# A change to a kernel

A Trainium2 kernel in raw Bass. Each change is traced through the code before it is run; then its result is given, and at the end why.

## The inputs

From the reference program:

~~~python
kernel_name = 'mk_gnn_resnorm_d4_gnn_r32_76b927'
~~~

The reference program's inputs, by name, type and shape:

~~~text
x: float32 [3125, 128]
src: int32 [100000]
dst: int32 [100000]
L0_gnn_W: float32 [128, 128]
L0_gnn_b: float32 [128]
L0_gnn_gamma: float32 [128]
L0_gnn_beta: float32 [128]
L1_gnn_We1: float32 [128, 128]
L1_gnn_be1: float32 [128]
L1_gnn_ln_g: float32 [128]
L1_gnn_ln_b: float32 [128]
L1_gnn_We2: float32 [128, 128]
L1_gnn_be2: float32 [128]
L1_gnn_Wg1: float32 [128, 512]
L1_gnn_as1: float32 [2, 256]
L1_gnn_ad1: float32 [2, 256]
L1_gnn_bg1: float32 [512]
L1_gnn_Ws1: float32 [128, 512]
L1_gnn_bs1: float32 [512]
L1_gnn_Wg2: float32 [512, 256]
L1_gnn_as2: float32 [2, 128]
L1_gnn_ad2: float32 [2, 128]
L1_gnn_bg2: float32 [256]
L1_gnn_Ws2: float32 [512, 256]
L1_gnn_bs2: float32 [256]
L1_gnn_Wd1: float32 [256, 128]
L1_gnn_bd1: float32 [128]
L1_gnn_Wd2: float32 [128, 128]
L1_gnn_bd2: float32 [128]
L2_gnn_W: float32 [128, 128]
L2_gnn_b: float32 [128]
L3_gnn_W1: float32 [128, 128]
L3_gnn_b1: float32 [128]
L3_gnn_W2: float32 [128, 128]
L3_gnn_b2: float32 [128]
~~~

## The kernel

This version passes the check below. Parts that the changes do not touch are left out, as marked.

~~~python
from contextlib import ExitStack, contextmanager
import concourse.bass as bass
from concourse import mybir
F32 = mybir.dt.float32
BF16 = mybir.dt.bfloat16
F16 = mybir.dt.float16
I32 = mybir.dt.int32
U8 = mybir.dt.uint8
ALU = mybir.AluOpType
ACT = mybir.ActivationFunctionType
AX = mybir.AxisListType.X
P = 128
NODES = 3125
EDGES = 100000
CH = 128
TILES = -(-NODES // P)
PADDED = TILES * P
LAST = NODES - (TILES - 1) * P
BANK = 512
BANKS = -(-NODES // BANK)
# ... lines 21 to 27 stand in the diff
EPS = 1e-5
class Kept:
    pass
def bank_width(b):
    return BANK if b < BANKS - 1 else LASTBANK
def make_constants(nc, k):
    step = k.sem("constants_step")
# ... lines 35 to 61 stand in the diff
    full = EDGES // P - (GROUPS - 1) * P
    tail = EDGES % P
    with nc.Block() as block:
        @block.sync
        def _(sp):
            for rows, edges in ((k.dst_rows, k.dst), (k.src_rows, k.src)):
                sp.dma_start(rows[:, 0:GROUPS - 1, :],
                             edges[0:whole].rearrange("(g p e) -> p g e", p=P, e=P)).then_inc(loaded, 16)
                sp.dma_start(rows[0:full, GROUPS - 1, :],
                             edges[whole:whole + full * P].rearrange("(p e) -> p e", e=P)).then_inc(loaded, 16)
                sp.dma_start(rows[full:full + 1, GROUPS - 1, 0:tail],
                             edges[whole + full * P:EDGES].rearrange("(p e) -> p e", p=1)).then_inc(loaded, 16)
            sp.wait_ge(loaded, 6 * 16)
def make_edge_tables(nc, k):
    step = k.sem("tables_step")
    turned = k.sem("tables_turned")
    dve_done = k.sem("tables_values")
    dst_flat = k.dst_rowsf[:, :, :]
    big = 1.0e6
# ... lines 81 to 101 stand in the diff
                nc.vector.tensor_scalar(k.cand_lo[:, :, g], k.cand_lo[:, :, g], k.chunk_number[:, g:g + 1],
                                        None, ALU.add).then_inc(step, 1)
            dve.wait_ge(step, 2 + 2 * GROUPS)
            nc.vector.tensor_reduce(k.range_part[:, 0, :], k.cand_lo[:, :, :], AX, ALU.min)
# ... lines 106 to 113 stand in the diff
            nc.vector.scalar_tensor_tensor(k.hi[:, :], k.lo[:, :], 1.0, k.hi[:, :], ALU.add,
                                           ALU.max).then_inc(step, 1)
            dve.wait_ge(step, base + 4)
            nc.vector.tensor_tensor(k.take[:, :], k.hi[:, :], k.lo[:, :], ALU.subtract).then_inc(step, 1)
            dve.wait_ge(step, base + 5)
            nc.vector.tensor_scalar(k.take[:, :], k.take[:, :], 1.0 / STEP, (STEP - 1) / (2 * STEP),
                                    ALU.mult, ALU.add).then_inc(step, 1)
            dve.wait_ge(step, base + 6)
            nc.vector.tensor_scalar(k.take[:, :], k.take[:, :], ROUND, None, ALU.add).then_inc(step, 1)
# ... lines 123 to 290 stand in the diff
    return row[:, :].unsqueeze(1).broadcast_to([P, TILES, row.shape[1]])
def along(col, width=CH):
    return col[:, :].unsqueeze(2).broadcast_to([P, TILES, width])
def load_inputs(nc, k):
    loaded = k.sem("inputs_loaded")
    cleared = k.sem("x_pad_cleared")
    with nc.Block() as block:
        @block.vector
        def _(dve):
            nc.vector.memset(k.x[:, TILES - 1, :], 0.0).then_inc(cleared, 1)
        @block.sync
        def _(sp):
            n = 0
            for tile, source in k.loads:
                sp.dma_start(tile, source, allow_slow_non_contiguous=True).then_inc(loaded, 16)
                n += 1
            sp.dma_start(k.x[:, 0:TILES - 1, :],
                         k.x_dram[0:(TILES - 1) * P, :].rearrange("(t p) c -> p t c", p=P)).then_inc(loaded, 16)
# ... lines 309 to 314 stand in the diff
    with nc.Block() as block:
        @block.tensor
        def _(pe):
            for b in range(BANKS):
# ... lines 319 to 321 left out
                last.then_inc(turned, 1)
        @block.scalar
        def _(act):
            for b in range(0, BANKS, 2):
                act.wait_ge(turned, b + 1)
                n = len(tiles[b]) * P
                nc.scalar.copy(out[:, b * BANK:b * BANK + n], k.ps[:, b, 0:n])
        @block.vector
        def _(dve):
            for b in range(1, BANKS, 2):
                dve.wait_ge(turned, b + 1)
                n = len(tiles[b]) * P
                nc.vector.tensor_copy(out[:, b * BANK:b * BANK + n], k.ps[:, b, 0:n])
def times_weights(nc, k, name, sources, finish):
    ready = k.sem(f"{name}_ready")
# ... lines 337 to 346 left out
def layer_norm(nc, k, name, rows, out, gain=None, bias=None):
    step = k.sem(f"{name}_norm_step")
    rooted = k.sem(f"{name}_norm_rooted")
    scaled = k.sem(f"{name}_norm_scaled")
    with nc.Block() as block:
        @block.vector
        def _(dve):
# ... lines 354 to 369 left out
            if gain is not None:
                dve.wait_ge(scaled, 1)
                nc.vector.tensor_tensor(out[:, :, 0:CH], out[:, :, 0:CH], over_tiles(gain), ALU.mult).then_inc(scaled, 1)
# ... lines 373 to 375 left out
        def _(act):
            act.wait_ge(step, 3)
            nc.scalar.activation(k.std[:, :], k.var[:, :], ACT.Sqrt).then_inc(rooted, 1)
# ... lines 379 to 399 stand in the diff
    with nc.Block() as block:
        @block.vector
        def _(dve):
            n = 0
            source = rows
            if scale is not None:
                nc.vector.tensor_tensor(rest[:, :, :], rows[:, :, 0:CH], along(scale), ALU.mult).then_inc(step, 1)
                n += 1
                source = rest
                dve.wait_ge(step, n)
            for i in range(3):
                nc.vector.tensor_copy(k.parts[i][:, :, :], source[:, :, 0:CH]).then_inc(step, 1)
                n += 1
                dve.wait_ge(step, n)
                if i < 2:
# ... lines 415 to 418 left out
                    source = rest
def sum_over_edges(nc, k, name, loops):
# ... lines 421 to 423 left out
    wide = k.counts_cast
    def in_pairs(eng, body):
        with eng.Fori(0, TILES // 2) as h:
            body(h * 2 + 1, 1)
            body(h * 2 + 2, 0)
# ... lines 429 to 433 left out
    with nc.Block() as block:
        @block.gpsimd
        def _(pool):
            nc.gpsimd.memset(k.aggT[:, NODES:PADDED], 0.0)
            nc.gpsimd.memset(k.scrap[:, 0:1], 0.0).then_inc(cast_free, 2)
        def caster(eng, copy, mine):
            def body(t, parity):
# ... lines 441 to 463 left out
        def _(pe):
            def tile(t, parity, cast_count, first=False):
                pe.wait_ge(cast[parity], cast_count)
                for i in range(3):
                    for b in range(BANKS):
                        w = bank_width(b)
                        last = nc.tensor.matmul(
                            k.ps[:, b, 0:w], k.parts[i][:, bass.ds(t, 1), :].rearrange("p t c -> p (t c)"),
                            wide[:, parity, b * BANK:b * BANK + w], start=(first and i == 0), stop=True,
                            skip_group_check=not (first and i == 0))
# ... lines 474 to 478 left out
            if loops:
                for t in range(TILES):
                    w = P if t < TILES - 1 else LAST
                    for i in range(3):
                        last = nc.tensor.matmul(k.ps2[:, t * P:t * P + w], k.parts[i][:, t, :],
                                                k.ident16[:, 0:w], start=False, stop=True,
                                                skip_group_check=True)
# ... lines 486 to 491 left out
def gcn_batch_norm_layer(nc, k):
# ... lines 493 to 497 left out
        def _(pe):
            nc.tensor.transpose(k.ps[:, 7, 0:P], k.w_l0[:, :], k.ident[:, :]).then_inc(weights_ready, 1)
        @block.scalar
        def _(act):
            act.wait_ge(weights_ready, 1)
            nc.scalar.copy(k.w_l0t[:, :], k.ps[:, 7, 0:P])
    r = k.rows_a
    r_step = k.sem("l0_relu_step")
    def finish(block, ready):
        @block.vector
        def _(dve):
            def body(tiles):
                for t in tiles:
                    last = nc.vector.scalar_tensor_tensor(r[:, t, :], k.ps2[:, t * P:(t + 1) * P],
                                                          k.dinv[:, t:t + 1], k.b_l0[:, :], ALU.mult, ALU.add)
                last.then_inc(r_step, 1)
            to_psum_ready(dve, ready, body)
        @block.scalar
        def _(act):
            act.wait_ge(r_step, BANKS)
            nc.scalar.activation(r[:, :, :], r[:, :, :], ACT.Relu)
    times_weights(nc, k, "l0", [(k.aggT, k.w_l0t[:, :])], finish)
    total = k.sem("l0_bn_total")
    step = k.sem("l0_bn_step")
# ... lines 522 to 531 left out
        def _(pe):
            sum_nodes(0, r)
            pe.wait_ge(step, 3)
            sum_nodes(1, squared)
# ... lines 536 to 557 left out
        def _(act):
            act.wait_ge(step, 4)
            nc.scalar.activation(k.bn_a[:, :], k.bn_b[:, :], ACT.Sqrt).then_inc(rooted, 1)
    layer_norm(nc, k, "l0", r, k.x)
def add_bias_rows(nc, k, name, sources, bias, out, residual=None, relu=False):
    step = k.sem(f"{name}_bias_step")
    def finish(block, ready):
        @block.vector
        def _(dve):
            for b in range(BANKS):
                lo, hi = 4 * b, min(4 * b + 4, TILES)
# ... lines 569 to 579 left out
        def _(act):
            nc.scalar.activation(rows[:, :, :], rows[:, :, :], ACT.Relu)
def load_attention(nc, k, slot, source, destination):
    loaded = k.sem(f"attention_loaded_{k.layer}")
# ... lines 584 to 586 left out
        def _(sp):
            for i, v in enumerate((source, destination)):
                sp.dma_start(slot[:, i * n:(i + 1) * n],
                             v.rearrange("h c -> (h c)").partition_broadcast(P)).then_inc(loaded, 16)
            sp.wait_ge(loaded, 32)
    scrap = slot[:, 2 * n:2 * n + 2048]
# ... lines 593 to 604 left out
def scale_sources(nc, k):
    step = k.sem(f"scale_step_{k.layer}")
    turned = k.sem(f"scale_turned_{k.layer}")
# ... lines 608 to 645 left out
    turned = k.sem(f"max_turned_{tag}")
    step = k.sem(f"max_step_{tag}")
# ... lines 648 to 688 left out
        def _(pe):
            pe.wait_ge(scanned, TILES + 1)
            for t in range(TILES):
                last = nc.tensor.transpose(k.ps2[:, t * P:(t + 1) * P], best[:, t * P:(t + 1) * P], k.ident[:, :])
            last.then_inc(turned, 1)
        @block.scalar
        def _(act):
            act.wait_ge(step, 11)
            nc.scalar.activation(k.own[:, :], k.own[:, :], ACT.Exp)
# ... lines 698 to 717 left out
        def _(act):
            for b in range(0, BANKS, 2):
                w = bank_width(b)
                act.wait_ge(spread, b + 1)
                nc.scalar.copy(out[:, b * BANK:b * BANK + w], k.ps[:, b, 0:w])
# ... lines 723 to 735 left out
    turned = k.sem(f"att_turned_{tag}")
    turned_free = k.sem(f"att_turned_free_{tag}")
    row_ready = k.sem(f"att_row_{tag}")
    step = k.sem(f"att_step_{tag}")
# ... lines 740 to 750 left out
        def _(pool):
            nc.gpsimd.memset(k.scrap[:, 0:1], 0.0).then_inc(weight_free, RING)
            nc.gpsimd.memset(k.scrap[:, 1:2], 0.0).then_inc(turned_free, 2)
# ... lines 754 to 829 left out
def elu_banks(nc, k, name, outputs, biases):
    ready = k.sem(f"{name}_ready")
# ... lines 832 to 836 left out
    with nc.Block() as block:
# ... lines 838 to 849 left out
        def _(dve):
            def first(n):
# ... lines 852 to 880 left out
def first_attention(nc, k):
    S = k.slots
# ... lines 883 to 892 left out
        def _(pool):
            nc.gpsimd.memset(h_rows[:, :, CH], 1.0)
    turn_rows(nc, k, "e_h", h_rows, h_chan)
    k.layer = "a"
    vectors, scrap = load_attention(nc, k, S[5], k.as1, k.ad1)
# ... lines 898 to 901 left out
        def _(pe):
            for t in range(TILES):
                last = nc.tensor.matmul(k.ps[:, 0, t * 4:t * 4 + 4], h_chan[:, t * P:(t + 1) * P],
                                        k.att_vec[:, 0, :], start=True, stop=True)
            last.then_inc(terms_ready, 1)
        @block.vector
        def _(dve):
            dve.wait_ge(terms_ready, 1)
            nc.vector.tensor_copy(k.terms[:, :, :], k.ps[:, 0, 0:TILES * 4].rearrange("p (t i) -> p t i", i=4))
            nc.vector.tensor_tensor(k.bias_a[:, :], k.b_g1[:, :], k.b_s1[:, :], ALU.add)
            nc.vector.tensor_tensor(k.bias_b[:, :], k.b_g2[:, :], k.b_s2[:, :], ALU.add)
    with nc.Block() as block:
        @block.vector
        def _(dve):
            nc.vector.tensor_scalar(k.bias_a_low[:, :], k.bias_a[:, :], -0.1, None, ALU.add)
# ... lines 917 to 930 left out
def second_attention(nc, k, h_chan, gathered):
    S = k.slots
# ... lines 933 to 935 left out
        def _(pool):
            for rows in h2:
                nc.gpsimd.memset(rows[:, NODES:PADDED], 0.0)
# ... lines 939 to 945 left out
        def _(sp):
            sp.dma_start(k.x_park, k.x[:, :, :]).then_inc(parked, 16)
            sp.wait_ge(parked, 16)
    vectors, scrap = load_attention(nc, k, S[7], k.as2, k.ad2)
# ... lines 950 to 952 left out
    ready = k.sem("g2_ready")
# ... lines 954 to 973 left out
        def _(act):
            for t in range(0, TILES, 2):
                act.wait_ge(ready, t + 1)
                nc.scalar.copy(features[0][:, t, 0:CH], k.ps[:, t % 6, 0:CH])
                nc.scalar.copy(features[1][:, t, 0:CH], k.ps[:, t % 6, CH:2 * CH]).then_inc(act_copied, 1)
# ... lines 979 to 987 left out
        def _(pool):
            for f in features:
                nc.gpsimd.memset(f[:, :, CH], 1.0)
# ... lines 991 to 1011 left out
    for head in range(2):
# ... lines 1013 to 1020 left out
        step = k.sem(f"elu_b{head}_step")
        exped = k.sem(f"elu_b{head}_exp")
        y, g, low = skips[head], k.dst_one_row, S[5]
        with nc.Block() as block:
# ... lines 1025 to 1036 left out
            def _(act, low=low, step=step, exped=exped):
                act.wait_ge(step, 2)
                nc.scalar.activation(low[:, 0:NODES], low[:, 0:NODES], ACT.Exp).then_inc(exped, 1)
# ... lines 1040 to 1042 left out
    with nc.Block() as block:
# ... lines 1044 to 1052 left out
        def _(dve):
# ... lines 1054 to 1059 left out
            dve.wait_ge(d_step, BANKS)
            nc.vector.scalar_tensor_tensor(y1[:, 0:NODES], y1[:, 0:NODES], 0.1, y1[:, 0:NODES], ALU.mult, ALU.max)
    fetched = k.sem("x_fetched")
    with nc.Block() as block:
        @block.sync
        def _(sp):
            sp.dma_start(k.x[:, :, :], k.x_park).then_inc(fetched, 16)
# ... lines 1067 to 1080 stand in the diff
    turn_rows(nc, k, "l2_x", k.x, k.slots[6])
    step = k.sem("l2_step")
    add_bias_rows(nc, k, "l2_own", [(k.slots[6], k.w_l2[:, :])], k.b_l2[:, :], k.rows_a)
    def finish(block, ready):
        @block.vector
        def _(dve):
            def body(tiles):
# ... lines 1088 to 1093 left out
            dve.wait_ge(step, BANKS)
# ... lines 1095 to 1097 left out
def gcn_layer(nc, k):
    split_rows(nc, k, "l3a", k.x, k.dinv, k.rows_a)
    sum_over_edges(nc, k, "l3a", True)
    step = k.sem("l3_step")
    def finish_first(block, ready):
        @block.vector
        def _(dve):
            def body(tiles):
                for t in tiles:
                    last = nc.vector.scalar_tensor_tensor(k.rows_b[:, t, :], k.ps2[:, t * P:(t + 1) * P],
                                                          k.dinv[:, t:t + 1], k.b_l3a[:, :], ALU.mult, ALU.add)
                last.then_inc(step, 1)
            to_psum_ready(dve, ready, body)
        @block.scalar
        def _(act):
            act.wait_ge(step, BANKS)
            nc.scalar.activation(k.rows_b[:, :, :], k.rows_b[:, :, :], ACT.Relu)
# ... lines 1115 to 1117 left out
    def finish_second(block, ready):
        @block.vector
        def _(dve):
            def body(tiles):
# ... lines 1122 to 1125 left out
            for b in range(BANKS):
                dve.wait_ge(ready, b + 1)
                body(range(4 * b, min(4 * b + 4, TILES)))
            dve.wait_ge(step, 2 * BANKS)
# ... lines 1130 to 1132 left out
def store_output(nc, k):
    stored = k.sem("output_stored")
    with nc.Block() as block:
        @block.sync
        def _(sp):
            sp.dma_start(k.out[0:(TILES - 1) * P, :].rearrange("(t p) c -> p t c", p=P),
                         k.x[:, 0:TILES - 1, :]).then_inc(stored, 16)
            sp.dma_start(k.out[(TILES - 1) * P:NODES, :], k.x[0:LAST, TILES - 1, :]).then_inc(stored, 16)
            sp.wait_ge(stored, 32)
def place(nc, ctx, k):
    def sb(name, shape, dt=F32):
        return ctx.enter_context(nc.sbuf_tensor(name, shape, dt))
    k.countsT = sb("countsT", [P, TILES, PADDED], U8)
    arena = sb("arena", [P, 8 * SLOT])
    k.slots = [arena[:, i * SLOT:(i + 1) * SLOT] for i in range(8)]
# ... lines 1148 to 1154 stand in the diff
    k.scrap = sb("scrap", [P, 4])
    k.deg, k.deg1, k.degm = (sb("deg", [P, TILES]), sb("deg1", [P, TILES]), sb("degm", [P, TILES]))
    k.droot, k.inv_deg, k.dinv = (sb("droot", [P, TILES]), sb("inv_deg", [P, TILES]), sb("dinv", [P, TILES]))
# ... lines 1158 to 1164 stand in the diff
    k.extremes, k.extreme, k.lowest = sb("extremes", [P, 4]), sb("extreme", [P, 4]), sb("lowest", [P, 2])
    k.extreme_col, k.extreme_diag = sb("extreme_col", [4, 1]), sb("extreme_diag", [4, 4])
    k.spread, k.inv_spread = sb("spread", [P, 2]), sb("inv_spread", [P, 2])
# ... lines 1168 to 1179 left out
    S = k.slots
# ... lines 1181 to 1188 left out
    late = [S[2][:, half + 1 + n * CH:half + 1 + (n + 1) * CH] for n in range(6)]
    k.w_l2, k.w_l3a, k.w_l3b, k.b_l2, k.b_l3a, k.b_l3b = late
    first = [S[6][:, n * CH:(n + 1) * CH] for n in range(7)]
    k.w_l0, k.w_l0t, k.b_l0, k.gamma_l0, k.beta_l0, k.bn_a, k.bn_b = first
    k.ring = arena[:, 5 * SLOT:5 * SLOT + RING * 13 * P].rearrange("p (r d) -> p r d", r=RING)
    k.att_rows = arena[:, 5 * SLOT:5 * SLOT + 13 * (CH + 1)].rearrange("p (t c) -> p t c", c=CH + 1)
    def row(name):
        return i[name].partition_broadcast(P)
# ... lines 1197 to 1204 stand in the diff
        (k.b_s1[:, :], cols("L1_gnn_bs1")),
        (k.w_g2[:, :, :], i["L1_gnn_Wg2"].rearrange("(q p) o -> p q o", p=P)), (k.b_g2[:, :], cols("L1_gnn_bg2")),
        (k.w_s2[:, :, :], i["L1_gnn_Ws2"].rearrange("(q p) o -> p q o", p=P)), (k.b_s2[:, :], cols("L1_gnn_bs2")),
# ... lines 1208 to 1213 stand in the diff
    def take(n, dt=F32, rows=P):
        words = n if dt in (F32, I32) else -(-n // 2)
        view = arena[0:rows, at[0]:at[0] + words]
        at[0] += words
# ... lines 1218 to 1243 stand in the diff
    def sem(name):
        held.append(nc.alloc_semaphore(name=name))
        return held[-1]
    k.sem = sem
# ... lines 1248 to 1250 left out
def graph_layers(nc, inputs, out):
    with ExitStack() as ctx:
# ... lines 1253 to 1256 left out
        with own_semaphores(nc, k):
            load_inputs(nc, k)
            make_constants(nc, k)
# ... lines 1260 to 1274 stand in the diff
_L1 = ("We1 be1 ln_g ln_b We2 be2 Wg1 as1 ad1 bg1 Ws1 bs1 Wg2 as2 ad2 bg2 Ws2 bs2 Wd1 bd1 Wd2 bd2").split()
_INS = (["x", "src", "dst"] + [f"L0_gnn_{n}" for n in ("W", "b", "gamma", "beta")]
# ... lines 1277 to 1293 left out
~~~

## The check

Each version is built for the chip and then run in the instruction-level simulator with its race detector on. The run must end, and the outputs must be finite and agree with the reference within bounds. A version can fail by a data race, a semaphore race, a deadlock, NaN or inf, wrong values, a read of memory that it has not written, or a refusal by the build. The simulator fills memory that was never written with NaN and refuses most reads of bytes that still belong to an earlier tile.

## Change 1, to the kernel above

~~~diff
--- before.py
+++ after.py
@@ -21,7 +21,12 @@
 LASTBANK = NODES - (BANKS - 1) * BANK
 CHUNKS = -(-EDGES // P)
 GROUPS = -(-CHUNKS // P)
-SHIFT = NODES // 2
+WINDOW = 32
+WAYS = P // WINDOW
+WINDOWS = -(-NODES // WINDOW)
+SPAN = (TILES // WAYS) * P + LAST
+BLOCKS = -(-SPAN // P)
+KEY = 4096
 STEP = 4
 ROUND = float(2 ** 23)
 SLOT = TILES * (CH + 1)
@@ -35,27 +40,29 @@
     with nc.Block() as block:
         @block.gpsimd
         def _(pool):
-            nc.gpsimd.iota(k.node_number[:, :], [[1, PADDED]], base=-SHIFT, channel_multiplier=0,
-                           allow_small_or_imprecise_dtypes=True)
-            nc.gpsimd.iota(k.chunk_number[:, :], [[P, GROUPS]], base=0, channel_multiplier=1,
-                           allow_small_or_imprecise_dtypes=True)
-            nc.gpsimd.iota(k.tile_start[:, :], [[P, TILES]], base=-SHIFT, channel_multiplier=0,
-                           allow_small_or_imprecise_dtypes=True)
             nc.gpsimd.memset(k.ones[:, :], 1.0).then_inc(step, 1)
             pool.wait_ge(step, 1)
             nc.gpsimd.affine_select(out=k.ident[:, :], in_=k.ones[:, :], compare_op=ALU.is_equal, fill=0.0,
                                     base=0, pattern=[[-1, P]], channel_multiplier=1).then_inc(step, 1)
-            nc.gpsimd.affine_select(out=k.before[:, :], in_=k.ones[0:TILES, 0:TILES + 1], compare_op=ALU.is_gt,
-                                    fill=0.0, base=0, pattern=[[1, TILES + 1]], channel_multiplier=-1)
-            pool.wait_ge(step, 2)
-            nc.gpsimd.tensor_copy(k.ident16[:, :], k.ident[:, :])
+            nc.gpsimd.affine_select(out=k.before[:, :], in_=k.ones[0:WINDOWS, 0:WINDOWS + 1], compare_op=ALU.is_gt,
+                                    fill=0.0, base=0, pattern=[[1, WINDOWS + 1]], channel_multiplier=-1)
+            nc.gpsimd.iota(k.chunk_number[:, :], [[P, GROUPS]], base=0, channel_multiplier=1,
+                           allow_small_or_imprecise_dtypes=True)
+            nc.gpsimd.iota(k.window_start[:, :], [[WINDOW, WINDOWS]], base=0, channel_multiplier=0,
+                           allow_small_or_imprecise_dtypes=True)
+            nc.gpsimd.iota(k.place_number[:, :], [[1, SPAN + SPAN % 2]], base=0, channel_multiplier=0,
+                           allow_small_or_imprecise_dtypes=True)
+            nc.gpsimd.iota(k.row_key[:, :, :], [[KEY, WAYS], [1, WINDOWS * WINDOW]], base=0, channel_multiplier=0,
+                           allow_small_or_imprecise_dtypes=True)
         @block.vector
         def _(dve):
             nc.vector.memset(k.dst_rows[:, GROUPS - 1, :], 4 * P * P)
             nc.vector.memset(k.src_rows[:, GROUPS - 1, :], -1)
             nc.vector.memset(k.zeros16[:, :], 0.0)
             nc.vector.memset(k.zeros[:, :], 0.0)
-            nc.vector.memset(k.counts_row[:, NODES:PADDED], 0.0)
+            dve.wait_ge(step, 2)
+            nc.vector.tensor_copy(k.ident16[:, :], k.ident[:, :])
+            nc.vector.tensor_reduce(k.fold[:, :], k.ident[:, :].rearrange("p (q m) -> p m q", q=WAYS), AX, ALU.add)
 def load_edges(nc, k):
     loaded = k.sem("edges_loaded")
     whole = (GROUPS - 1) * P * P
@@ -81,21 +88,29 @@
     with nc.Block() as block:
         @block.vector
         def _(dve):
-            nc.vector.tensor_scalar(k.dst_rowsf[:, :, :], k.dst_rows[:, :, :], float(-SHIFT), None,
+            nc.vector.tensor_copy(k.dst_rowsf[:, :, :], k.dst_rows[:, :, :]).then_inc(dve_done, 1)
+            nc.vector.tensor_scalar(k.place_high[:, :, :], k.src_rows[:, :, :], 9, 7, ALU.arith_shift_right,
+                                    ALU.logical_shift_left).then_inc(dve_done, 1)
+            nc.vector.tensor_scalar(k.way[:, :, :], k.src_rows[:, :, :], 7, WAYS - 1, ALU.arith_shift_right,
+                                    ALU.bitwise_and).then_inc(dve_done, 1)
+            dve.wait_ge(dve_done, 3)
+            nc.vector.tensor_scalar(k.src_rows[:, :, :], k.src_rows[:, :, :], P - 1, None,
+                                    ALU.bitwise_and).then_inc(dve_done, 1)
+            nc.vector.scalar_tensor_tensor(k.key_rowsf[:, :, :], k.way[:, :, :], float(KEY), k.dst_rowsf[:, :, :],
+                                           ALU.mult, ALU.add).then_inc(dve_done, 1)
+            dve.wait_ge(dve_done, 5)
+            nc.vector.tensor_tensor(k.src_rowsf[:, :, :], k.src_rows[:, :, :], k.place_high[:, :, :],
                                     ALU.add).then_inc(dve_done, 1)
-            nc.vector.tensor_scalar(k.src_rowsf[:, :, :], k.src_rows[:, :, :], float(-SHIFT), None,
-                                    ALU.add).then_inc(dve_done, 1)
-            dve.wait_ge(dve_done, 2)
             nc.vector.tensor_reduce(k.chunk_max[:, :], dst_flat, AX, ALU.max)
             nc.vector.tensor_reduce(k.chunk_min[:, :], dst_flat, AX, ALU.min).then_inc(step, 1)
-            nc.vector.tensor_scalar(k.tile_end[:, :], k.tile_start[:, :], float(P), None, ALU.add)
+            nc.vector.tensor_scalar(k.window_end[:, :], k.window_start[:, :], float(WINDOW), None, ALU.add)
             nc.vector.tensor_scalar(k.chunk_next[:, :], k.chunk_number[:, :], 1.0, None,
                                     ALU.add).then_inc(step, 1)
             dve.wait_ge(step, 2)
             for g in range(GROUPS):
-                nc.vector.tensor_scalar(k.cand_lo[:, :, g], k.tile_start[:, :], k.chunk_max[:, g:g + 1], big,
+                nc.vector.tensor_scalar(k.cand_lo[:, :, g], k.window_start[:, :], k.chunk_max[:, g:g + 1], big,
                                         ALU.is_gt, ALU.mult).then_inc(step, 1)
-                nc.vector.tensor_scalar(k.cand_hi[:, :, g], k.tile_end[:, :], k.chunk_min[:, g:g + 1],
+                nc.vector.tensor_scalar(k.cand_hi[:, :, g], k.window_end[:, :], k.chunk_min[:, g:g + 1],
                                         k.chunk_next[:, g:g + 1], ALU.is_gt, ALU.mult)
             dve.wait_ge(step, 2 + GROUPS)
             for g in range(GROUPS):
@@ -106,8 +121,8 @@
             nc.vector.tensor_reduce(k.range_part[:, 1, :], k.cand_hi[:, :, :], AX, ALU.max).then_inc(step, 1)
             base = 3 + 2 * GROUPS
             dve.wait_ge(turned, 2)
-            nc.vector.tensor_reduce(k.lo[:, :], k.ps[0:TILES, 4, 0:P], AX, ALU.min).then_inc(step, 1)
-            nc.vector.tensor_reduce(k.hi[:, :], k.ps[0:TILES, 5, 0:P], AX, ALU.max).then_inc(step, 1)
+            nc.vector.tensor_reduce(k.lo[:, :], k.ps[0:WINDOWS, 4, 0:P], AX, ALU.min).then_inc(step, 1)
+            nc.vector.tensor_reduce(k.hi[:, :], k.ps[0:WINDOWS, 5, 0:P], AX, ALU.max).then_inc(step, 1)
             dve.wait_ge(step, base + 2)
             nc.vector.tensor_scalar(k.lo[:, :], k.lo[:, :], float(CHUNKS - 2), None, ALU.min).then_inc(step, 1)
             dve.wait_ge(step, base + 3)
@@ -123,168 +138,121 @@
             dve.wait_ge(step, base + 7)
             nc.vector.tensor_scalar(k.take[:, :], k.take[:, :], -ROUND, float(STEP), ALU.add, ALU.mult).then_inc(step, 1)
             dve.wait_ge(turned, 3)
-            nc.vector.tensor_copy(k.dst_cols[:, :], k.ps2[:, 0:GROUPS * P])
+            nc.vector.tensor_copy(k.key_cols[:, :], k.ps2[:, 0:GROUPS * P])
             nc.vector.tensor_copy(k.src_cols[:, :], k.ps2[:, 2 * BANK:2 * BANK + GROUPS * P])
             dve.wait_ge(turned, 4)
-            nc.vector.tensor_copy(k.table[:, 0:TILES + 1], k.ps[0:1, 6, 0:TILES + 1])
-            nc.vector.tensor_copy(k.lo_row[:, :], k.ps[0:1, 7, 0:TILES]).then_inc(step, 1)
+            nc.vector.tensor_copy(k.table[:, 0:WINDOWS + 1], k.ps[0:1, 6, 0:WINDOWS + 1])
+            nc.vector.tensor_copy(k.lo_row[:, :], k.ps[0:1, 7, 0:WINDOWS]).then_inc(step, 1)
             dve.wait_ge(step, base + 9)
-            nc.vector.tensor_tensor(k.table[:, TILES + 1:2 * TILES + 1], k.lo_row[:, :], k.ps[0:1, 6, 0:TILES],
+            nc.vector.tensor_tensor(k.table[:, WINDOWS + 1:2 * WINDOWS + 1], k.lo_row[:, :], k.ps[0:1, 6, 0:WINDOWS],
                                     ALU.subtract)
         @block.tensor
         def _(pe):
+            pe.wait_ge(dve_done, 6)
             pe.wait_ge(step, 3 + 2 * GROUPS)
             for i in range(2):
-                nc.tensor.transpose(k.ps[0:TILES, 4 + i, 0:P], k.range_part[:, i, :],
+                nc.tensor.transpose(k.ps[0:WINDOWS, 4 + i, 0:P], k.range_part[:, i, :],
                                     k.ident[:, :]).then_inc(turned, 1)
-            for table, start in ((k.dst_rowsf, 0), (k.src_rowsf, 2 * BANK)):
+            for table, start in ((k.key_rowsf, 0), (k.src_rowsf, 2 * BANK)):
                 for g in range(GROUPS):
                     last = nc.tensor.transpose(k.ps2[:, start + g * P:start + g * P + P], table[:, g, :],
                                                k.ident[:, :])
             last.then_inc(turned, 1)
             pe.wait_ge(step, 3 + 2 * GROUPS + 8)
-            nc.tensor.matmul(k.ps[0:1, 6, 0:TILES + 1], k.take[:, :], k.before[:, :], start=True, stop=True)
-            nc.tensor.matmul(k.ps[0:1, 7, 0:TILES], k.lo[:, :], k.ident[0:TILES, 0:TILES],
+            nc.tensor.matmul(k.ps[0:1, 6, 0:WINDOWS + 1], k.take[:, :], k.before[:, :], start=True, stop=True)
+            nc.tensor.matmul(k.ps[0:1, 7, 0:WINDOWS], k.lo[:, :], k.ident[0:WINDOWS, 0:WINDOWS],
                              start=True, stop=True).then_inc(turned, 1)
-SPLIT_BANK = BANKS // 2
-PART_BANKS = (range(0, SPLIT_BANK), range(SPLIT_BANK, BANKS))
-PART_START = (0, SPLIT_BANK * BANK)
-PART_END = (SPLIT_BANK * BANK, NODES)
 def build_counts(nc, k):
     onehot_ready = k.sem("onehot_ready")
     onehot_free = k.sem("onehot_free")
-    acc_free = k.sem("acc_free")
     rows_ready = k.sem("rows_ready")
-    rows_stored = [k.sem(f"rows_stored{i}") for i in range(2)]
-    def ranges(eng, j):
-        first = eng.value_load(k.table[0:1, bass.ds(j, 1)], min_val=0, max_val=TILES * (GROUPS * P))
-        end = eng.value_load(k.table[0:1, bass.ds(j + 1, 1)], min_val=0, max_val=TILES * (GROUPS * P))
+    turn_ready = k.sem("turn_ready")
+    turn_free = k.sem("turn_free")
+    most = WINDOWS * GROUPS * P
+    def ranges(eng, w):
+        first = eng.value_load(k.table[0:1, bass.ds(w, 1)], min_val=0, max_val=most)
+        end = eng.value_load(k.table[0:1, bass.ds(w + 1, 1)], min_val=0, max_val=most)
         return first, end
+    def turned(parity):
+        return k.ps[:, 4 + parity, :].bitcast(BF16)
     with nc.Block() as block:
         @block.gpsimd
         def _(pool):
             nc.gpsimd.memset(k.scrap[:, 0:1], 0.0).then_inc(onehot_free, STEP)
-            nc.gpsimd.memset(k.scrap[:, 1:2], 0.0).then_inc(acc_free, BANKS)
-            nc.gpsimd.memset(k.scrap[:, 2:3], 0.0).then_inc(rows_stored[0], 16)
-            nc.gpsimd.memset(k.scrap[:, 3:4], 0.0).then_inc(rows_stored[1], 16)
-        @block.vector
-        def _(dve):
-            with dve.Fori(0, TILES) as j:
-                first, end = ranges(dve, j)
-                shift = dve.value_load(k.table[0:1, bass.ds(j + (TILES + 1), 1)],
-                                       min_val=-TILES * GROUPS * P, max_val=GROUPS * P)
-                for part, taken in enumerate((first, end)):
-                    a, z = PART_START[part], PART_END[part]
-                    z += (z - a) % 2
-                    with dve.Fori(first, end, STEP) as u:
-                        for b in range(STEP):
-                            chunk = nc.s_assert_within(
-                                u + shift + b, 0, GROUPS * P - 1,
-                                skip_runtime_bounds_check_because="ranges end at the last chunk, rounded up to STEP")
-                            dve.wait_ge(onehot_free, u + taken + (b + 1))
-                            nc.vector.tensor_scalar(k.onehot_dst[:, b, :], k.node_number[:, bass.ds(j * P, P)],
-                                                    k.dst_cols[:, bass.ds(chunk, 1)], None, ALU.is_equal)
-                            nc.vector.tensor_scalar(k.onehot_src[:, b, 0:z - a], k.node_number[:, a:z],
-                                                    k.src_cols[:, bass.ds(chunk, 1)], None,
-                                                    ALU.is_equal).then_inc(onehot_ready, 1)
-        @block.tensor
-        def _(pe):
-            with pe.Fori(0, TILES) as j:
-                first, end = ranges(pe, j)
-                for part, taken in enumerate((first, end)):
-                    for b in PART_BANKS[part]:
-                        w = bank_width(b)
-                        pe.wait_ge(acc_free, j * BANKS + (b + 1))
-                        nc.tensor.matmul(k.ps[:, b, 0:w], k.zeros16[:, :], k.node_number[:, 0:w],
-                                         start=True, stop=True)
-                    with pe.Fori(first, end, STEP) as u:
-                        for i in range(STEP):
-                            pe.wait_ge(onehot_ready, u + taken + (i + 1))
-                            for b in PART_BANKS[part]:
-                                w = bank_width(b)
-                                at = b * BANK - PART_START[part]
-                                last = nc.tensor.matmul(k.ps[:, b, 0:w], k.onehot_dst[:, i, :],
-                                                        k.onehot_src[:, i, at:at + w],
-                                                        start=False, stop=True, skip_group_check=True)
-                            last.then_inc(onehot_free, 1)
-        @block.scalar
-        def _(act):
-            with act.Fori(0, TILES) as j:
-                first, end = ranges(act, j)
-                for part, taken in enumerate((first, end)):
-                    act.wait_ge(onehot_free, end + taken + STEP)
-                    act.wait_ge(rows_stored[part], j * 16 + 16)
-                    for b in PART_BANKS[part]:
-                        w = bank_width(b)
-                        nc.scalar.activation(k.counts_row[:, b * BANK:b * BANK + w], k.ps[:, b, 0:w], ACT.Copy,
-                                             accum_out=k.deg_part[:, bass.ds(j * BANKS + b, 1)]).then_inc(acc_free, 1)
-        @block.sync
-        def _(sp):
-            with sp.Fori(0, TILES) as j:
-                for part in range(2):
-                    a, z = PART_START[part], PART_END[part]
-                    z = z if part == 0 else PADDED
-                    sp.wait_ge(acc_free, j * BANKS + (BANKS + PART_BANKS[part][-1] + 1))
-                    sp.dma_start(k.counts_dram[bass.ds(j * P, P), a:z],
-                                 k.counts_row[:, a:z]).then_inc(rows_stored[part], 16)
-            for part in range(2):
-                sp.wait_ge(rows_stored[part], 16 * (TILES + 1))
-TURNS = [(q, min(8, TILES - q)) for q in range(0, TILES, 8)]
-TURNS_ACT = TURNS[0:2]
-TURNS_DVE = TURNS[2:4]
-def turn_counts(nc, k):
-    row_loaded = [k.sem(f"turn_row{i}_loaded") for i in range(2)]
-    act_ready = k.sem("turn_act_ready")
-    dve_ready = k.sem("turn_dve_ready")
-    act_free = k.sem("turn_act_free")
-    dve_free = k.sem("turn_dve_free")
-    def banks(parity, n):
-        return k.ps[:, 4 * parity + n, :].bitcast(BF16)
-    with nc.Block() as block:
-        @block.gpsimd
-        def _(pool):
-            nc.gpsimd.memset(k.scrap[:, 0:1], 0.0).then_inc(act_free, 4)
-            nc.gpsimd.memset(k.scrap[:, 1:2], 0.0).then_inc(dve_free, 4)
-        def in_pairs(eng, body):
-            with eng.Fori(0, TILES - 1, 2) as j:
-                body(j, 0)
-                body(j + 1, 1)
-            body(TILES - 1, 0)
-        @block.sync
-        def _(sp):
-            def load(j, parity):
-                sp.wait_ge(dve_free, j * 2 + 2)
-                sp.dma_start(k.turn_rows[:, parity, :], k.counts_dram[bass.ds(j * P, P), :]).then_inc(
-                    row_loaded[parity], 16)
-            in_pairs(sp, load)
-        @block.tensor
-        def _(pe):
-            def turn(j, parity):
-                pe.wait_ge(row_loaded[parity], (j - parity) * 8 + 16)
-                for n, (q, m) in enumerate(TURNS):
-                    if n < 2:
-                        pe.wait_ge(act_free, j * 2 + (n + 1))
-                    else:
-                        pe.wait_ge(dve_free, j * 2 + (n - 1))
-                    for i in range(m):
-                        last = nc.tensor.transpose(banks(parity, n)[:, i * P:(i + 1) * P],
-                                                   k.turn_rows[:, parity, (q + i) * P:(q + i + 1) * P],
-                                                   k.ident16[:, :])
-                    last.then_inc(act_ready if n < 2 else dve_ready, 1)
-            in_pairs(pe, turn)
-        def copy_out(eng, copy, turns, first, ready, free):
-            def body(j, parity):
-                for n, (q, m) in enumerate(turns):
-                    eng.wait_ge(ready, j * 2 + (n + 1))
-                    copy(k.countsT[:, q:q + m, bass.ds(j * P, P)],
-                         banks(parity, first + n)[:, 0:m * P].rearrange("p (t d) -> p t d", d=P)).then_inc(free, 1)
-            in_pairs(eng, body)
-        @block.scalar
-        def _(act):
-            copy_out(act, nc.scalar.copy, TURNS_ACT, 0, act_ready, act_free)
-        @block.vector
-        def _(dve):
-            copy_out(dve, nc.vector.tensor_copy, TURNS_DVE, 2, dve_ready, dve_free)
+            nc.gpsimd.memset(k.scrap[:, 1:2], 0.0).then_inc(rows_ready, 2)
+            nc.gpsimd.memset(k.counts_row[:, :, SPAN:BLOCKS * P], 0.0).then_inc(turn_ready, 2)
+            nc.gpsimd.memset(k.scrap[:, 2:3], 0.0).then_inc(turn_free, 2)
+        @block.vector
+        def _(dve):
+            with dve.Fori(0, WINDOWS) as w:
+                first, end = ranges(dve, w)
+                shift = dve.value_load(k.table[0:1, bass.ds(w + (WINDOWS + 1), 1)], min_val=-most,
+                                       max_val=GROUPS * P)
+                with dve.Fori(first, end, STEP) as u:
+                    for b in range(STEP):
+                        chunk = nc.s_assert_within(
+                            u + shift + b, 0, GROUPS * P - 1,
+                            skip_runtime_bounds_check_because="ranges end at the last chunk, rounded up to STEP")
+                        dve.wait_ge(onehot_free, u + (b + 1))
+                        nc.vector.tensor_scalar(
+                            k.onehot_key[:, b, :].rearrange("p (q d) -> p q d", q=WAYS),
+                            k.row_key[:, :, bass.ds(w * WINDOW, WINDOW)], k.key_cols[:, bass.ds(chunk, 1)], None,
+                            ALU.is_equal)
+                        nc.vector.tensor_scalar(k.onehot_place[:, b, :], k.place_number[:, :],
+                                                k.src_cols[:, bass.ds(chunk, 1)], None,
+                                                ALU.is_equal).then_inc(onehot_ready, 1)
+        @block.tensor
+        def _(pe):
+            def accumulate(w, parity):
+                first, end = ranges(pe, w)
+                banks = [(k.ps[:, 2 * parity, :], 0, BANK), (k.ps[:, 2 * parity + 1, 0:SPAN - BANK], BANK, SPAN)]
+                pe.wait_ge(rows_ready, w + 1)
+                for bank, a, z in banks:
+                    nc.tensor.matmul(bank, k.zeros16[:, :], k.place_number[:, a:z], start=True, stop=True)
+                with pe.Fori(first, end, STEP) as u:
+                    for i in range(STEP):
+                        pe.wait_ge(onehot_ready, u + (i + 1))
+                        for bank, a, z in banks:
+                            last = nc.tensor.matmul(bank, k.onehot_key[:, i, :], k.onehot_place[:, i, a:z],
+                                                    start=False, stop=True, skip_group_check=True)
+                        last.then_inc(onehot_free, 1)
+            def turn(w, parity):
+                pe.wait_ge(rows_ready, w + 3)
+                pe.wait_ge(turn_free, w + 1)
+                for i in range(BLOCKS):
+                    last = nc.tensor.transpose(turned(parity)[:, i * P:(i + 1) * P],
+                                               k.counts_row[:, parity, i * P:(i + 1) * P], k.ident16[:, :])
+                last.then_inc(turn_ready, 1)
+            accumulate(0, 0)
+            with pe.Fori(0, (WINDOWS - 2) // 2) as h:
+                for i in range(2):
+                    accumulate(h * 2 + (i + 1), 1 - i)
+                    turn(h * 2 + i, i)
+            accumulate(WINDOWS - 1, 1)
+            turn(WINDOWS - 2, 0)
+            turn(WINDOWS - 1, 1)
+        @block.scalar
+        def _(act):
+            def copy_rows(w, parity):
+                first, end = ranges(act, w)
+                act.wait_ge(onehot_free, end + STEP)
+                act.wait_ge(turn_ready, w + 1)
+                nc.scalar.activation(k.counts_row[:, parity, 0:SPAN],
+                                     k.ps2[:, 2 * parity * BANK:2 * parity * BANK + SPAN], ACT.Copy,
+                                     accum_out=k.row_sums[:, bass.ds(w, 1)]).then_inc(rows_ready, 1)
+            def write_turned(w, parity):
+                act.wait_ge(turn_ready, w + 3)
+                nc.scalar.activation(k.countsT[:, :, bass.ds(w * WINDOW, WINDOW)],
+                                     turned(parity)[:, 0:TILES * WINDOW].rearrange("p (t d) -> p t d", d=WINDOW),
+                                     ACT.Copy).then_inc(turn_free, 1)
+            copy_rows(0, 0)
+            with act.Fori(0, (WINDOWS - 2) // 2) as h:
+                for i in range(2):
+                    copy_rows(h * 2 + (i + 1), 1 - i)
+                    write_turned(h * 2 + i, i)
+            copy_rows(WINDOWS - 1, 1)
+            write_turned(WINDOWS - 2, 0)
+            write_turned(WINDOWS - 1, 1)
 def node_rows(slot, width=CH):
     return slot[:, 0:TILES * width].rearrange("p (t c) -> p t c", c=width)
 def over_tiles(row):
@@ -309,6 +277,14 @@
             sp.wait_ge(cleared, 1)
             sp.dma_start(k.x[0:LAST, TILES - 1, :], k.x_dram[(TILES - 1) * P:NODES, :]).then_inc(loaded, 16)
             sp.wait_ge(loaded, 16 * (n + 2))
+def load_weights(nc, k, name, loads):
+    loaded = k.sem(f"{name}_loaded")
+    with nc.Block() as block:
+        @block.sync
+        def _(sp):
+            for tile, source in loads:
+                sp.dma_start(tile, source).then_inc(loaded, 16)
+            sp.wait_ge(loaded, 16 * len(loads))
 def turn_rows(nc, k, name, rows, out, padded=True):
     turned = k.sem(f"{name}_turned")
     tiles = [range(4 * b, min(4 * b + 4, TILES)) for b in range(BANKS)]
@@ -379,21 +355,35 @@
 def degrees(nc, k):
     step = k.sem("degree_step")
     rooted = k.sem("degree_rooted")
-    with nc.Block() as block:
-        @block.vector
-        def _(dve):
-            nc.vector.tensor_reduce(k.deg[:, :], k.deg_part[:, :].rearrange("p (t b) -> p t b", b=BANKS),
-                                    AX, ALU.add).then_inc(step, 1)
-            dve.wait_ge(step, 1)
+    folded = k.sem("degree_folded")
+    per_tile = P // WINDOW
+    with nc.Block() as block:
+        @block.tensor
+        def _(pe):
+            for j in range(per_tile):
+                n = len(range(j, WINDOWS, per_tile))
+                last = nc.tensor.matmul(k.ps[j * WINDOW:(j + 1) * WINDOW, 0, 0:n], k.fold[:, :],
+                                        k.row_sums[:, j:WINDOWS:per_tile], start=True, stop=True)
+            last.then_inc(folded, 1)
+        @block.vector
+        def _(dve):
+            nc.vector.memset(k.deg[:, :], 0.0).then_inc(step, 1)
+            dve.wait_ge(folded, 1)
+            for j in range(per_tile):
+                n = len(range(j, WINDOWS, per_tile))
+                rows = slice(j * WINDOW, (j + 1) * WINDOW)
+                last = nc.vector.tensor_copy(k.deg[rows, 0:n], k.ps[rows, 0, 0:n])
+            last.then_inc(step, 1)
+            dve.wait_ge(step, 2)
             nc.vector.tensor_scalar(k.deg1[:, :], k.deg[:, :], 1.0, None, ALU.add).then_inc(step, 1)
             nc.vector.tensor_scalar(k.degm[:, :], k.deg[:, :], 1.0, None, ALU.max).then_inc(step, 1)
-            dve.wait_ge(step, 3)
+            dve.wait_ge(step, 4)
             nc.vector.reciprocal(k.inv_deg[:, :], k.degm[:, :])
             dve.wait_ge(rooted, 1)
             nc.vector.reciprocal(k.dinv[:, :], k.droot[:, :])
         @block.scalar
         def _(act):
-            act.wait_ge(step, 2)
+            act.wait_ge(step, 3)
             nc.scalar.activation(k.droot[:, :], k.deg1[:, :], ACT.Sqrt).then_inc(rooted, 1)
 def split_rows(nc, k, name, rows, scale, rest):
     step = k.sem(f"{name}_split")
@@ -1067,14 +1057,6 @@
             sp.wait_ge(fetched, 16)
     add_bias_rows(nc, k, "e_out", [(y1, k.w_d2[:, :])], k.b_d2[:, :], k.rows_a, residual=k.x)
     layer_norm(nc, k, "e_out", k.rows_a, k.x)
-def load_late_weights(nc, k):
-    loaded = k.sem("late_loaded")
-    with nc.Block() as block:
-        @block.sync
-        def _(sp):
-            for tile, source in k.late_loads:
-                sp.dma_start(tile, source).then_inc(loaded, 16)
-            sp.wait_ge(loaded, 16 * len(k.late_loads))
 def mean_layer(nc, k):
     split_rows(nc, k, "l2", k.x, None, k.rows_a)
     sum_over_edges(nc, k, "l2", False)
@@ -1148,7 +1130,6 @@
     k.psum = ctx.enter_context(nc.psum_tensor("ps", [P, 8, BANK], F32))
     k.ps = k.psum
     k.ps2 = k.psum[:, :, :].rearrange("p b c -> p (b c)")
-    k.counts_dram = nc.dram_tensor("counts_rows", (PADDED, PADDED), BF16, kind="Internal").ap()
     k.x_park = nc.dram_tensor("x_park", (P, TILES, CH), F32, kind="Internal").ap()
     k.ident, k.ones, k.zeros = sb("ident", [P, P]), sb("ones", [P, P]), sb("zeros", [P, P])
     k.ident16 = sb("ident16", [P, P], BF16)
@@ -1158,7 +1139,7 @@
     k.var, k.std, k.rstd = (sb("var", [P, TILES]), sb("std", [P, TILES]), sb("rstd", [P, TILES]))
     k.node_max, k.dst_one, k.dst_small = (sb("node_max", [P, TILES]), sb("dst_one", [P, TILES]), sb("dst_small", [P, TILES]))
     k.own, k.own_small, k.att_inv = (sb("own", [P, TILES]), sb("own_small", [P, TILES]), sb("att_inv", [P, TILES]))
-    k.deg_part = sb("deg_part", [P, TILES * BANKS])
+    k.row_sums, k.fold = sb("row_sums", [P, WINDOWS]), sb("fold", [P, WINDOW])
     k.stats, k.moments = sb("stats", [P, TILES, 6]), sb("moments", [P, TILES, 2])
     k.terms = sb("terms", [P, TILES, 4])
     k.src_small, k.src_unit = sb("src_small", [P, TILES, 2]), sb("src_unit", [P, TILES, 2])
@@ -1197,8 +1178,6 @@
     def cols(name):
         return i[name].rearrange("(o p) -> p o", p=P)
     k.loads = [
-        (k.w_l0, i["L0_gnn_W"]), (k.b_l0, row("L0_gnn_b")), (k.gamma_l0, row("L0_gnn_gamma")),
-        (k.beta_l0, row("L0_gnn_beta")),
         (k.w_e1[:, :], i["L1_gnn_We1"]), (k.b_e1[:, :], row("L1_gnn_be1")), (k.ln_g[:, :], row("L1_gnn_ln_g")),
         (k.ln_b[:, :], row("L1_gnn_ln_b")), (k.w_e2[:, :], i["L1_gnn_We2"]), (k.b_e2[:, :], row("L1_gnn_be2")),
         (k.w_g1[:, :], i["L1_gnn_Wg1"]), (k.b_g1[:, :], cols("L1_gnn_bg1")), (k.w_s1[:, :], i["L1_gnn_Ws1"]),
@@ -1208,6 +1187,8 @@
         (k.w_d1[:, :, :], i["L1_gnn_Wd1"].rearrange("(q p) o -> p q o", p=P)), (k.b_d1[:, :], cols("L1_gnn_bd1")),
         (k.w_d2[:, :], i["L1_gnn_Wd2"]), (k.b_d2[:, :], row("L1_gnn_bd2")),
     ]
+    k.first_loads = [(k.w_l0, i["L0_gnn_W"]), (k.b_l0, row("L0_gnn_b")), (k.gamma_l0, row("L0_gnn_gamma")),
+                     (k.beta_l0, row("L0_gnn_beta"))]
     k.late_loads = [(k.w_l2, i["L2_gnn_W"]), (k.w_l3a, i["L3_gnn_W1"]), (k.w_l3b, i["L3_gnn_W2"]),
                     (k.b_l2, row("L2_gnn_b")), (k.b_l3a, row("L3_gnn_b1")), (k.b_l3b, row("L3_gnn_b2"))]
     at = [SLOT]
@@ -1218,26 +1199,32 @@
         return view if dt == F32 else view.bitcast(dt)
     def groups(view):
         return view.rearrange("p (g e) -> p g e", e=P)
+    rows = at[0]
     k.dst_rows, k.src_rows = groups(take(GROUPS * P, I32)), groups(take(GROUPS * P, I32))
-    k.dst_rowsf, k.src_rowsf = groups(take(GROUPS * P)), groups(take(GROUPS * P))
-    k.dst_cols, k.src_cols = take(GROUPS * P), take(GROUPS * P)
-    k.node_number = take(PADDED, F16)
-    k.zeros16, k.counts_row = take(P, BF16), take(PADDED, BF16)
-    k.onehot_dst = take(STEP * P, BF16).rearrange("p (b e) -> p b e", b=STEP)
-    wide = PART_END[1] - PART_START[1] + 1
-    wide += -wide % 4
-    k.onehot_src = take(STEP * wide, BF16).rearrange("p (b e) -> p b e", b=STEP)
-    k.turn_rows = take(2 * PADDED, BF16).rearrange("p (b e) -> p b e", b=2)
-    k.cand_lo = take(GROUPS * TILES).rearrange("p (t g) -> p t g", g=GROUPS)
-    k.cand_hi = take(GROUPS * TILES).rearrange("p (t g) -> p t g", g=GROUPS)
-    k.range_part = take(2 * TILES).rearrange("p (i t) -> p i t", i=2)
+    k.dst_rowsf = groups(take(GROUPS * P))
+    k.way, k.place_high = groups(take(GROUPS * P, I32)), groups(take(GROUPS * P, I32))
+    k.key_rowsf, k.src_rowsf = k.way.bitcast(F32), k.place_high.bitcast(F32)
+    k.cand_lo = take(GROUPS * WINDOWS).rearrange("p (t g) -> p t g", g=GROUPS)
+    k.cand_hi = take(GROUPS * WINDOWS).rearrange("p (t g) -> p t g", g=GROUPS)
+    end = at[0]
+    at[0] = rows
+    even = SPAN + SPAN % 2
+    k.onehot_key = take(STEP * P, BF16).rearrange("p (b e) -> p b e", b=STEP)
+    k.onehot_place = take(STEP * even, BF16).rearrange("p (b e) -> p b e", b=STEP)
+    k.counts_row = take(2 * BLOCKS * P, BF16).rearrange("p (b e) -> p b e", b=2)
+    assert at[0] <= end
+    at[0] = end
+    k.key_cols, k.src_cols = take(GROUPS * P), take(GROUPS * P)
+    k.place_number, k.zeros16 = take(even, F16), take(P, BF16)
+    k.row_key = take(WAYS * WINDOWS * WINDOW).rearrange("p (q d) -> p q d", q=WAYS)
+    k.range_part = take(2 * WINDOWS).rearrange("p (i t) -> p i t", i=2)
     k.chunk_number, k.chunk_next = take(GROUPS), take(GROUPS)
     k.chunk_max, k.chunk_min = take(GROUPS), take(GROUPS)
-    k.tile_start, k.tile_end = take(TILES), take(TILES)
-    k.lo, k.hi, k.take = take(1, rows=TILES), take(1, rows=TILES), take(1, rows=TILES)
-    k.before = take(TILES + 1, rows=TILES)
-    k.table, k.lo_row = take(2 * TILES + 1, I32, 1), take(TILES, rows=1)
-    assert at[0] <= 6 * SLOT, at[0]
+    k.window_start, k.window_end = take(WINDOWS), take(WINDOWS)
+    k.lo, k.hi, k.take = take(1, rows=WINDOWS), take(1, rows=WINDOWS), take(1, rows=WINDOWS)
+    k.before = take(WINDOWS + 1, rows=WINDOWS)
+    k.table, k.lo_row = take(2 * WINDOWS + 1, I32, 1), take(WINDOWS, rows=1)
+    assert at[0] <= 8 * SLOT
 @contextmanager
 def own_semaphores(nc, k):
     held = []
@@ -1260,15 +1247,15 @@
             load_edges(nc, k)
             make_edge_tables(nc, k)
             build_counts(nc, k)
-            turn_counts(nc, k)
             degrees(nc, k)
+            load_weights(nc, k, "first", k.first_loads)
             gcn_batch_norm_layer(nc, k)
         with own_semaphores(nc, k):
             chan, gathered = first_attention(nc, k)
         with own_semaphores(nc, k):
             second_attention(nc, k, chan, gathered)
         with own_semaphores(nc, k):
-            load_late_weights(nc, k)
+            load_weights(nc, k, "late", k.late_loads)
             mean_layer(nc, k)
             gcn_layer(nc, k)
             store_output(nc, k)
~~~

### Trace

1. The diff, hunk by hunk.
 - Constants: `SHIFT` goes. New values are `WINDOW`=32, `WAYS`=4, `WINDOWS`=98, `SPAN`=6·128+53=821, `BLOCKS`=7, `KEY`=4096.
 - `make_constants`: new iotas `window_start`, `place_number`, `row_key`. `ident16` moves to DVE; `fold` is new there.
 - `make_edge_tables`: integer shifts give `way` and `place_high`, then `key_rowsf` and `src_rowsf`. Tables widen from 25 to 98.
 - `build_counts`: rewritten over PSUM banks 0-3 and 4-5 with semaphores `rows_ready`, `turn_ready`, `turn_free`. `turn_counts` and its DRAM buffer go.
 - `load_weights` is new and replaces `load_late_weights`. `degrees` folds `row_sums` with PE.
 - `place`: arena views are overlaid and the assert becomes `8 * SLOT`. The L0 weights are loaded after `degrees`.

2. Constants. DVE runs `dve.wait_ge(step, 2)` before reading `k.ident`; step 2 is the increment on the `affine_select` that writes it. `before` keeps j>p on [98,99] and reads `ones` after `pool.wait_ge(step, 1)`. `fold[p,m]` sums `ident[p, 32q+m]`, which is 1 where p%32=m. `place_number` reaches 821 in fp16, which holds it exactly. `row_key` defaults to F32 with a maximum of 3·4096+3135=15423, also exact.

3. Index arithmetic. Source 3124: 3124>>9=6, so the high part is 768; 3124>>7=24 gives way 0; 3124&127=52; the place is 820, below 821. Source 511 gives way 3, place 127. Padding -1: the arithmetic shift gives -1, the left shift gives -128, and -128+127=-1, so no place matches. Its key is 65536+12288, which matches no row. Does in-place masking of `src_rows` overtake its readers? `dve.wait_ge(dve_done, 3)` comes first. `key_rowsf` overlays `way` element for element, after the same wait; `src_rowsf` overlays `place_high` after wait 5. Six increments are made, and PE waits for 6.

4. Tables. GROUPS is 7. `range_part[:, i, :]` [128,98] transposes to [98,128] in banks 4 and 5. `take` [98,1] against `before` [98,99] gives 99 prefix values. Shifts stand at 99..196 of 197 entries, and the code reads `w + (WINDOWS + 1)`: 99 for w=0, 196 for w=97. A width of one chunk gives 0.25+0.375=0.625, rounded to 1, so four chunks: no window is empty. With lo at most 780, chunks past 781 are sentinel rows, and they lie below 896. The key transposes fill columns 0..895 (banks 0-1), the source ones 1024..1919 (banks 2-3).

5. The one-hot ring. DVE waits `onehot_free` ≥ u+b+1, with 4 credited. At u=0, b=0 it needs 1. At u=4, b=0 it needs 5, which means chunk 0 has been consumed. PE waits `onehot_ready` ≥ u+i+1. The increment sits on the second matmul, and the Trainium skill's TensorE page states that matmuls start and complete in program order, so both reads of the slot are over.

6. Accumulate and copy. `rows_ready` starts with 2 from Pool. accumulate(0) needs 1, accumulate(1) needs 2, and accumulate(2) needs 3, hence copy_rows(0) finished with banks 0-1. accumulate(97) needs 98, which is 2+96 copies, including window 95 of the same parity. Can ACT's increment stand in for Pool's? copy_rows(0) waits for `end` consumed chunks (`end + STEP` with the 4 credited), which PE supplies only after Pool's rows_ready increment. No.

7. Turn. turn(0) needs `rows_ready` 3 and `turn_free` 1; turn(2) needs `turn_free` 3, so write_turned(0) is done. copy_rows(2) needs `turn_ready` 3, so turn(0) has read parity 0. write_turned(97) needs `turn_ready` 100 = 2+98. Pool zeroes columns 821..895 with the `turn_ready` increment, ACT passes that wait before its own increment, and PE follows ACT: the pad is ordered transitively. The loop runs h=0..47, ending in accumulate(96), turn(95); the tail handles 97, 96, 97.

8. Deadlock question. PE runs acc0, acc1, turn0, acc2, turn1; ACT runs copy0, copy1, write0, copy2, write1. turn0 waits for copy0, which needs only acc0. copy2 needs acc2 and turn0, both ahead of turn1. No cycle appears.

9. Layout. Block i puts place p on partition p, and column 128i+32q+d=32(4i+q)+d, so `(t d)` of 800 columns is the source tile by destination. Seven blocks take 896·2=1792 bytes of one bank. bf16 runs are even and aligned, as the PSUM rule wants. ACT's 821-column read spans two banks; the Trainium skill's advanced page permits multi-bank reads. PE is then in the other pair or in banks 4-5.

10. `countsT` columns: windows reach 3136, while the old code filled 3200. Does anything read 3136..3199? The printed matmuls use `bank_width(b)` and stop at 3125. The caster, scan and attention reads are left out, so this stays a residual risk. U8 cannot carry NaN, and those columns concern only padding destinations.

11. `degrees`. Window j+4t maps to partition 32j+d and column t; counts are 25, 25, 24, 24. Outputs start at 0/32/64/96, legal column tiles, in separate quadrants. `deg` is zeroed first. The memset and copies are both DVE writes to `deg` with no wait on `step` 1 between them: can the copy land first? ScalarE/VectorE queues are strict FIFO by the PSUM page, and the vector page says the next op does not start until the pipe empties, apart from instructions not held; the copies also sit behind a PE matmul. Write after write in that queue is the thin spot, since the stale cases measured there are reads. Steps then count memset 1, copy 2, deg1 3, degm 4, and the waits at 2, 3 and 4 match.

12. Arena words: 3225+5852=9077 (overlay 2796 of 5852); +1792, +475, +12544=23888; +196+28+196+3+99+197+98=24705, below 25800. The overlaid views are written only in a later block. This now enters S[6] and S[7]. `k.w_l0` and its neighbours in S[6] are loaded after `degrees`. No printed line places an early load in S[7]; lines 1181 to 1188 are left out. `row_sums` plus `fold` is 130 words against 175 removed.

13. Weighing. Indices, semaphores, banks and space close. The riskiest new access is PE's read of `counts_row` with its zeroed pad, closed by `act.wait_ge(turn_ready, w + 1)` before ACT's `rows_ready` increment. What remains are unseen reads of `countsT` past 3136, unseen tenants of S[7], and the `deg` memset order. The forecast is a pass.

Verdict before the run: it passes the check (chance of passing: 71 in 100).

### Result

The version failed with a data race.

~~~text
RaceCondition: Single-core race (core 0)
WRITE(deg) without proper synchronization with prior op WRITE(deg) which is DVE instruction #2174, but this WRITE is only synchronized with DVE instructions through #2173.
Prior Instruction I-833 : DVE Memset out=[dt.float32@deg_set:[[25, 128], [1, 25]]] mode=Const constant=0  update:S[degree_step]++1
Current Instruction I-835 : DVE TensorCopy wait:S[degree_folded]>=1 out=[dt.float32@deg_set:[[25, 32], [1, 25]]] in=[dt.float32@ps_set:[[4096, 32], [1, 25]]] 
~~~

## Trying a fix

Step 11 named this thin spot. The prior write, DVE #2174 (I-833), is the `deg` memset; the `tensor_copy` I-835 waits only for `degree_folded`, so it is synchronized through #2173. A wait on the memset's own `degree_step` increment supplies the missing order.

~~~diff
--- before.py
+++ after.py
@@ -369,4 +369,5 @@
         def _(dve):
             nc.vector.memset(k.deg[:, :], 0.0).then_inc(step, 1)
+            dve.wait_ge(step, 1)
             dve.wait_ge(folded, 1)
             for j in range(per_tile):
~~~

The memset raises `degree_step` to 1, and all four copies into `deg` now follow that count. No increment is added, so the waits at 2, 3 and 4 keep their meaning, and the awaited memset stands ahead in the same queue, so no deadlock arises. The copies write disjoint partitions. A fault hidden behind this one may remain: reads of `countsT` past column 3136, or a left-out tenant of S[7]. A pass is likely. Chance of passing: 84 in 100.

The patched version passed the check.

The pass confirms that a wait on the memset's own increment removes the reported race, and that the waits at 2, 3 and 4 still hold; the patched version was not run on a chip. The patch cures the fault and keeps the whole change: PE's fold matmuls may still run beside the clear. The forecast's doubts, `countsT` past 3136 and S[7], produced no failure in this check.

## Why change 1 failed

The message shows the rule that was broken: two VectorE writes of the same bytes need a wait or an explicit drain between them that covers the first one's completion. Before the change `deg` had a single writer, a `tensor_reduce`.

On a chip the harm is unclear. The Trainium skill's VectorE page measures stale reads after a same-engine write, and says a next op that is not held may start earlier; this run does not show whether the two writes could land out of order there.

The trace in hindsight. Step 11 went wrong. It asked the right question, "can the copy land first?", then leaned on "ScalarE/VectorE queues are strict FIFO" and on the pipe emptying. That is issue order and a start gap; the VectorE page says of the drain that it is "not a data-visibility fence". "The copies also sit behind a PE matmul" was assumed to help, though the printed PE block waits on nothing from DVE in `degrees`.

The printed code showed the answer: the same block waits on `step` after its other dependent DVE writes, as in `dve.wait_ge(step, 2)`, and had no such wait between the memset and the copies. Step 13 then listed the order as a leftover and forecast a pass; its "Indices, semaphores, banks and space close" was false for the semaphores.

When two VectorE instructions write the same bytes, as a clear and a later overwrite do, look for an explicit drain between them or a wait on the first write's own increment or on that of a later VectorE compute instruction (not a nop); a wait on another engine's increment counts only if that engine had waited for the first write, directly or transitively through other engines' waits.
